# A change to a kernel

A Trainium2 kernel in raw Bass. Each change is traced through the code before it is run; then its result is given, and at the end why.

## The inputs

The reference program's inputs, by name, type and shape:

~~~text
x: float32 [2, 512, 128]
ctx_1024: float32 [2, 77, 128]
L0_xattn_in_proj_w: float32 [384, 128]
L0_xattn_in_proj_b: float32 [384]
L0_xattn_out_w: float32 [128, 128]
L0_xattn_out_b: float32 [128]
L0_xattn_score_w: float32 [1, 128]
L0_xattn_score_b: float32 [1]
L1_xattn_WQ1: float32 [128, 128]
L1_xattn_WK1: float32 [128, 128]
L1_xattn_WV1: float32 [128, 128]
L1_xattn_WQ2: float32 [128, 128]
L1_xattn_WK2: float32 [128, 128]
L1_xattn_WV2: float32 [128, 128]
L1_xattn_W_ff1: float32 [128, 512]
L1_xattn_b_ff1: float32 [512]
L1_xattn_W_ff2: float32 [512, 128]
L1_xattn_b_ff2: float32 [128]
L1_xattn_g1: float32 [128]
L1_xattn_be1: float32 [128]
L1_xattn_g2: float32 [128]
L1_xattn_be2: float32 [128]
L1_xattn_g3: float32 [128]
L1_xattn_be3: float32 [128]
L2_xattn_ln1_g: float32 [128]
L2_xattn_ln1_b: float32 [128]
L2_xattn_sa_wq: float32 [128, 128]
L2_xattn_sa_bq: float32 [128]
L2_xattn_sa_wk: float32 [128, 128]
L2_xattn_sa_bk: float32 [128]
L2_xattn_sa_wv: float32 [128, 128]
L2_xattn_sa_bv: float32 [128]
L2_xattn_sa_wo: float32 [128, 128]
L2_xattn_sa_bo: float32 [128]
L2_xattn_ln2_g: float32 [128]
L2_xattn_ln2_b: float32 [128]
L2_xattn_ca_wq: float32 [128, 128]
L2_xattn_ca_bq: float32 [128]
L2_xattn_ca_wk: float32 [128, 128]
L2_xattn_ca_bk: float32 [128]
L2_xattn_ca_wv: float32 [128, 128]
L2_xattn_ca_bv: float32 [128]
L2_xattn_ca_wo: float32 [128, 128]
L2_xattn_ca_bo: float32 [128]
L2_xattn_ln3_g: float32 [128]
L2_xattn_ln3_b: float32 [128]
L2_xattn_fc1_w: float32 [128, 512]
L2_xattn_fc1_b: float32 [512]
L2_xattn_fc2_w: float32 [512, 128]
L2_xattn_fc2_b: float32 [128]
L3_xattn_ln1_g: float32 [128]
L3_xattn_ln1_b: float32 [128]
L3_xattn_ln2_g: float32 [128]
L3_xattn_ln2_b: float32 [128]
L3_xattn_ln3_g: float32 [128]
L3_xattn_ln3_b: float32 [128]
L3_xattn_a1_wq: float32 [128, 128]
L3_xattn_a1_wk: float32 [128, 128]
L3_xattn_a1_wv: float32 [128, 128]
L3_xattn_a1_wo: float32 [128, 128]
L3_xattn_a1_bo: float32 [128]
L3_xattn_a2_wq: float32 [128, 128]
L3_xattn_a2_wk: float32 [128, 128]
L3_xattn_a2_wv: float32 [128, 128]
L3_xattn_a2_wo: float32 [128, 128]
L3_xattn_a2_bo: float32 [128]
L3_xattn_ff_w1: float32 [128, 1024]
L3_xattn_ff_b1: float32 [1024]
L3_xattn_ff_w2: float32 [512, 128]
L3_xattn_ff_b2: float32 [128]
L3_xattn_d_q1: float32 [1]
L3_xattn_d_k1: float32 [1]
L3_xattn_d_v1: float32 [1]
L3_xattn_d_w1: float32 [1]
L3_xattn_d_q2: float32 [1]
L3_xattn_d_k2: float32 [1]
L3_xattn_d_v2: float32 [1]
L3_xattn_d_w2: float32 [1]
~~~

## The kernel

This version passes the check below. Parts that the changes do not touch are left out, as marked.

~~~python
from contextlib import ExitStack
import numpy as np
import concourse.bass as bass
from concourse import mybir
F32 = mybir.dt.float32
BF16 = mybir.dt.bfloat16
F16 = mybir.dt.float16
I16 = mybir.dt.int16
ALU = mybir.AluOpType
ACT = mybir.ActivationFunctionType
AX = mybir.AxisListType.X
P = 128
D = 128
B, N, M = 2, 512, 77
H = 16
DH = D // H
QB = N // P
T = B * QB
NT = B * N
U = B * H
TOPK = 10
FF = 512
FC = FF // P
# ... lines 24 to 30 left out
ONE_SCALE = float(np.float32(1.0) / np.sqrt(np.float32(D)))
COLUMNS = [("L0_xattn_in_proj_b", 2), ("L0_xattn_score_w", 1), ("L1_xattn_b_ff1", 4),
# ... lines 33 to 36 left out
           ("L3_xattn_ln3_g", 1), ("L3_xattn_ln3_b", 1), ("L3_xattn_ff_b1", 8),
# ... lines 38 to 46 left out
BIAS = {"L1.ff": "L1_xattn_b_ff2", "L2.ca0": "L2_xattn_sa_bo", "L2.co": "L2_xattn_ca_bo", "L2.ff": "L2_xattn_fc2_b",
        "L3.ca0": "L3_xattn_a1_bo", "L3.co": "L3_xattn_a2_bo", "L3.ff": "L3_xattn_ff_b2"}
# ... lines 49 to 61 left out
VW = DH + 1
def spare_row(v):
    return BAND - 1 - DH * v
FILLS = ((1, 0), (2,), (3,))
FILL_AT = {0: 2 * P, 1: 0, 2: 0, 3: 0}
ROUND_BEHIND, KEYS_BEHIND, VALUES_BEHIND = 3, 7, 8
# ... lines 68 to 74 stand in the diff
SCORE_SLOT = (2, 0, 1, 2, 0, 1, 1, 2) + (2, 0, 1, 2, 0, 1, 2, 0)
HIDDEN_1, OUTPUTS_1 = (2, 3, 4, 5), 6
HIDDEN_2, OUTPUTS_2 = (2, 3, 0, 1), 4
CROSS_GROUPS = [(0, 6), (6, 6), (12, 4)]
FLAT = H * M
FLAT_BLOCKS = -(-FLAT // P)
FLAT_SUMS_BEHIND, FLAT_ROUND_BEHIND, FLAT_KEYS_BEHIND, FLAT_VALUES_BEHIND = 2, 2, 4, 5
MAX_AT = 320
STOP = 3
def flat_pieces():
    for h in range(H):
        m = 0
        while m < M:
            block, p = divmod(h * M + m, P)
# ... lines 89 to 96 left out
def build(nc, ins, out, stop=99):
    ctx = ExitStack()
    with ctx:
# ... lines 100 to 102 left out
        families = {
            "one": (["L1.sa", "L1.ca"], dict(s=T, exp=T, t=T, pt=T, o=T, m=T, x=T)),
            "heads": (["L2.sa", "L2.ca"], dict(sc=0, max=4 * T, maxT=B * V, qs=B * V, s=8 * T, e=8 * T,
                                               pv=4 * T, o=B * V, ot=B * V, out=B * V)),
            "ints": (["L3.sa"], dict(s=PAIRS, nm=PAIRS, m=PAIRS, exp=2 * PAIRS, recip=PAIRS // 2, rounded=2 * PAIRS,
                                     pt=PAIRS, pv=PAIRS)),
            "cross": (["L3.ca"], dict(s=T, parts=T, mt=T, mtsb=T, sub=T, exp=T, recip=T, scaled=T, rounded=T, keys=T, pv=T, q=B)),
            "ff": (["L1.ff", "L2.ff", "L3.ff"], dict(h=B * FC, hid=B * FC)),
            "add": (["L1.ff", "L2.ca0", "L2.co", "L2.ff", "L3.ca0", "L3.co", "L3.ff"], dict(o=B, x=B, biased=B)),
            "postnorm": (["L1.ln1", "L1.ln2", "L1.ln3"], dict(xh=B, scaled=B, x=B)),
            "norm": (["L2.ln1", "L2.ln2", "L2.ln3", "L3.ln1", "L3.ln2", "L3.ln3"], dict(xh=B)),
# ... lines 114 to 119 left out
        def count(stage, signal):
            return shared.get(f"{stage}.{signal}", ("", 0))[1]
        def S(name):
            name = shared.get(name, (name, 0))[0]
            if name not in sems:
                sems[name] = ctx.enter_context(nc.semaphore(name.replace(".", "_")))
            return sems[name]
# ... lines 127 to 141 left out
        l3_w1, l3_w2 = sb("l3_w1", [P, 2 * FF]), sb("l3_w2", [P, FC, D])
# ... lines 143 to 157 left out
        xT = sb("xT", [P, NT])
        xh = sb("xh", [P, T, D])
# ... lines 160 to 164 left out
        hid = e_buf[:, :, :].rearrange("p a (c n) -> p (a c) n", n=NT)
# ... lines 166 to 203 left out
        l0_ao = sb("l0_ao", [TOPK, B, D])
# ... lines 205 to 226 left out
        ps = ctx.enter_context(nc.psum_tensor("ps", [P, 8, 512], F32))
        ps_flat = ps[:, :, :].rearrange("p b c -> p (b c)")
        def tile(a, i):
            return a[:, i * P:(i + 1) * P]
        def col(name, k=0):
            return cols[:, COL[name] + k:COL[name] + k + 1]
# ... lines 233 to 236 left out
        def half(a, i):
            return a[:, i * N:(i + 1) * N]
        def half_rows(a, i):
            return a[:, i * QB:(i + 1) * QB, :]
        def turned(n):
            return S(f"L3.turned{n % TURNING}"), 16 * (n // TURNING + 1)
        def bank_rows(k):
            return ps[:, k, :].rearrange("p (t d) -> p t d", d=D)
        x_dram = ins["x"].rearrange("b (t p) d -> p (b t) d", p=P)
        out_dram = out.rearrange("b (t p) d -> p (b t) d", p=P)
        ln_index = {}
        for layer in ("L1", "L2", "L3"):
            for k in range(3):
                ln_index[f"{layer}.ln{k + 1}"] = len(ln_index)
        def ln_turn(name, k):
            if name in ("L1.ln3", "L2.ln1"):
                return B * ln_index["L1.ln3"] + 2 * k + (1 if name == "L1.ln3" else 2)
            return B * ln_index[name] + k + 1
        states = [(name, k) for names in (("L1.sa",), ("L1.ca",), ("L1.ff",), ("L2.sa",), ("L2.ca0", "L2.ca"),
                                          ("L2.co", "L2.ff"), ("L3.sa",), ("L3.ca0", "L3.ca"), ("L3.co",), ("L3.ff",))
                  for k in range(B) for name in names]
        def state(name, k):
            return states.index((name, k)) + 1
        def turnings(name, k):
            return sum(other not in ("L1.sa", "L3.ca0", "L3.co") for other, _ in states[:state(name, k)])
        def pair_of(n):
            m, pair = divmod(n, 2)
            g, qb = divmod(m, QB)
            return pair, g // V, g % V, qb
        final, final_each = {0: ("L0.x", QB), 1: ("L1.ln3.x", 1), 2: ("L2.ff.x", 1)}.get(stop, ("L3.ff.x", 1))
        block = ctx.enter_context(nc.Block())
        @block.sync
        def _(sp):
            sp.dma_start(x[:, :, :], x_dram).then_inc(S("x.loaded"), 16)
            sp.dma_start(in_proj[:, 0:3, :], ins["L0_xattn_in_proj_w"].rearrange("(t p) d -> p t d", p=P)
                         ).then_inc(S("inproj.loaded"), 16)
            sp.dma_start(in_proj[:, 3, :], ins["L0_xattn_out_w"]).then_inc(S("inproj.loaded"), 16)
            sp.dma_start(ctx_rows[:, :, :], ins["ctx_1024"].rearrange("b m d -> m b d")).then_inc(S("ctx.loaded"), 16)
            sp.dma_start(col_rows[:, :], ins["columns"]).then_inc(S("cols.loaded"), 16)
            sp.dma_start(scalar_row[:, :], ins["scalars"]).then_inc(S("scalars.loaded"), 16)
            sp.dma_start(rows[:, :, :], ins["rows"]).then_inc(S("rows.loaded"), 16)
            for k in range(0, len(SQUARE), SQUARE_LOAD):
                n = min(SQUARE_LOAD, len(SQUARE) - k)
                sp.dma_start(wsq[:, k:k + n, :], ins["squares"][k:k + n].rearrange("n p d -> p n d")
                             ).then_inc(S("weights.loaded" if k else "ctxw.loaded"), 16)
            sp.dma_start(cos_t[:, :], rope_dram[0]).then_inc(S("rope.loaded"), 16)
            sp.dma_start(sin_t[:, :], rope_dram[1]).then_inc(S("rope.loaded"), 16)
            sp.dma_start(spread[:, :, :].rearrange("p n d -> p (n d)"), ins["spread"].broadcast_to([P, len(SPREAD) * D])
                         ).then_inc(S("spread.loaded"), 16)
            for w1, w2, n1, n2 in ((l1_w1, l1_w2, "L1_xattn_W_ff1", "L1_xattn_W_ff2"),
                                   (l2_w1, l2_w2, "L2_xattn_fc1_w", "L2_xattn_fc2_w"),
                                   (l3_w1, l3_w2, "L3_xattn_ff_w1", "L3_xattn_ff_w2")):
                sp.dma_start(w1[:, :], ins[n1]).then_inc(S("ffw.loaded"), 16)
                sp.dma_start(w2[:, :, :], ins[n2].rearrange("(c p) d -> p c d", p=P)).then_inc(S("ffw.loaded"), 16)
            sp.wait_ge(S("L3.vflat.base"), 1)
            sp.wait_ge(S("ctx.quant"), 2)
            for h, m, n, block, p in flat_pieces():
                sp.dma_start(v_flat[p:p + n, :, block, h * DH:(h + 1) * DH], vc3[m:m + n, :, h * DH:(h + 1) * DH]
                             ).then_inc(S("L3.vflat"), 16)
            if stop >= 3:
                for n in range(PAIRS):
                    done, value = turned(n)
                    sp.wait_ge(S("ints.rounded"), 2 * (n + 1))
                    if n >= TURNING:
                        sp.wait_ge(S("ints.pt"), n - TURNING + 1)
                    sp.dma_start_transpose(t_turned[n % TURNING].rearrange("p (c q) -> p c q", q=P),
                                           t_rows[n % TURNING].rearrange("p j n -> p (j n)")).then_inc(done, 16)
                for i in range(T):
                    done, value = turned(PAIRS + i)
                    sp.wait_ge(S("cross.rounded"), i + 1)
                    if i >= len(flat_turned):
                        sp.wait_ge(S("cross.keys"), i - len(flat_turned) + 1)
                    sp.dma_start_transpose(flat_turned[i % len(flat_turned)].rearrange("p (c q) -> p c q", q=P),
# ... lines 310 to 317 stand in the diff
                return pool.affine_select(out=m, in_=m if src is None else src, compare_op=op, fill=fill, base=base,
                                          pattern=pattern, channel_multiplier=mult)
            pool.memset(ident[:, :], 0.0).then_inc(S("const.base"), 1)
            pool.memset(ident16[:, :], 0.0).then_inc(S("const.base"), 1)
            pool.memset(no_weight[:, :], 0.0).then_inc(S("const.base"), 1)
            pool.memset(hide_q[:, :], 0.0).then_inc(S("const.base"), 1)
# ... lines 324 to 350 left out
            for v in range(V):
                pool.tensor_scalar(km2[:, :, v, :], kc2, band_mask[:, v:v + 1], 0.0, ALU.mult, ALU.add
                                   ).then_inc(S("ctx.masked"), 1)
                pool.tensor_scalar(k12[:, :, v, :], kc2, band_mask[:, v:v + 1], band_one[:, v:v + 1],
                                   ALU.mult, ALU.add).then_inc(S("ctx.masked"), 1)
# ... lines 356 to 359 left out
            def rstds_of(name, k):
                r = rstd[:, k * QB:(k + 1) * QB]
                pool.wait_ge(S("ln.mv"), ln_turn(name, k))
                pool.tensor_scalar(r, mv[:, k * QB:(k + 1) * QB, 1], EPS, None, ALU.add).then_inc(S("ln.ve"), 1)
# ... lines 364 to 370 left out
            def add_bias(name, free, k, halves):
                pool.wait_ge(S(free), count(*free.rsplit(".", 1)) + halves)
                bias = spread[:, SPREAD.index(BIAS[name]), :].unsqueeze(1).broadcast_to([P, QB, D])
                pool.tensor_tensor(half_rows(x, k), half_rows(x, k), bias, ALU.add).then_inc(S("add.biased"), 1)
            def by_cosines(side, src, k):
                pool.wait_ge(S("L2.sa.qk"), 2 * k + side + 1)
                pool.tensor_tensor(half(ta, side), half(src, k), cos_t[:, :], ALU.mult).then_inc(S("L2.sa.cos"), 1)
# ... lines 378 to 389 left out
            pool.wait_ge(S("spread.loaded"), 16)
            if stop >= 1:
# ... lines 392 to 398 left out
                for h in range(B):
                    rstds_of("L1.ln3", h)
                    if h and stop >= 2:
                        pool.wait_ge(S("rope.loaded"), 32)
# ... lines 403 to 431 left out
            def shift_pairs():
# ... lines 433 to 437 left out
                def rounded(n):
# ... lines 439 to 441 left out
                    for j in range(2):
                        c = 2 * (n % 8) + j
                        pool.tensor_scalar(t_rows[n % TURNING][:, j, :], e_ring[n % len(e_ring)][:, j, :],
                                          stats[:, 2, c:c + 1], 0.0, ALU.mult, ALU.add).then_inc(S("ints.rounded"), 1)
# ... lines 446 to 452 left out
            def flat_scaled():
                for i in range(T):
# ... lines 455 to 460 left out
                    pool.wait_ge(S("cross.recip"), i + 1)
                    pool.tensor_tensor(e, e, cr_rec[:, i % 4, :].unsqueeze(2).broadcast_to([P, H, M]), ALU.mult
                                       ).then_inc(S("cross.scaled"), 1)
            if stop >= 2:
# ... lines 465 to 467 left out
                if stop >= 3:
# ... lines 469 to 472 left out
                    pool.tensor_tensor(over_keys, hi, rest, ALU.add).then_inc(S("L3.over"), 1)
# ... lines 474 to 487 left out
        def _(pe):
            def turn_half(src, ready, k, each=1, bank=None):
                bank = k if bank is None else bank
                pe.wait_ge(S(ready), count(*ready.rsplit(".", 1)) + each * (k + 1))
                for t in range(QB):
                    mm = pe.transpose(ps[:, bank, t * P:(t + 1) * P], src[:, k * QB + t, :], ident[:, :])
                mm.then_inc(S("state.turned"), 1)
# ... lines 495 to 499 left out
            def qkv(name, wq, wk, wv, k):
                pe.wait_ge(S("state.T"), state(name, k))
# ... lines 502 to 507 left out
            def single_head():
                def width(i):
                    return (i % QB + 1) * P if i < T else M
                def scores(i):
                    if i >= 2:
                        pe.wait_ge(S("one.exp"), i - 1)
# ... lines 514 to 519 left out
                def turn(i):
                    pe.wait_ge(S("one.exp"), i + 1)
# ... lines 522 to 539 left out
                def queries(k):
                    pe.wait_ge(S("state.T"), state("L1.ca", k))
# ... lines 542 to 556 left out
                turn_half(xh, "L1.ln1.xh", 0)
# ... lines 558 to 565 left out
                turn_half(xh, "L1.ln1.xh", 1)
# ... lines 567 to 578 left out
                turn_half(xh, "L1.ln2.xh", 0)
# ... lines 580 to 582 left out
            def out_rows(name, w2, k, bank=4):
                pe.wait_ge(S("ff.hid"), count(name, "hid") + FC * (k + 1))
                for t in range(QB):
                    o = ps[:, bank + k, t * P:(t + 1) * P]
                    for c in range(FC):
                        mm = pe.matmul(o, tile(hid[:, c, :], k * QB + t), w2[:, c, :], start=(c == 0), stop=(c == FC - 1))
                mm.then_inc(S("add.o"), 1)
            def hidden_blocks(name, w1, banks, blocks):
                for n in blocks:
                    k, c = divmod(n, FC)
                    if c == 0:
                        pe.wait_ge(S("state.T"), state(name, k))
                    if n >= 4:
# ... lines 596 to 616 stand in the diff
                    o = ps[:, bank, t * P:(t + 1) * P]
                    mm = pe.matmul(o, tile(xT, k * QB + t), wo, start=True, stop=True)
                mm.then_inc(S(f"{name}.o"), 1)
            def causal_maxima():
                for g in range(B * V):
                    b, v = divmod(g, V)
# ... lines 623 to 641 left out
            def head_shifts(name, quads, groups, bank):
                pe.wait_ge(S("heads.max"), count(name, "max") + quads)
                for g in groups:
                    b, v = divmod(g, V)
# ... lines 646 to 654 left out
            def second_queries(k):
                pe.wait_ge(S("state.T"), state("L2.ca", k))
                project("L2.ca", W["L2_xattn_ca_wq"], k, 7).then_inc(S("L2.ca.q.mm"), 1)
            def second_swapped(k):
                pe.wait_ge(S("L2.ca.qraw"), k + 1)
                pe.matmul(ps[:, 7, :], swap[:, :], half(qT, k), start=True, stop=True).then_inc(S("L2.ca.swapped"), 1)
            def self_heads(between):
                def scores(m):
                    g, kb = divmod(m, QB)
                    b, v = divmod(g, V)
# ... lines 665 to 690 left out
                for m in range(last + PV_BEHIND):
                    if m < last:
                        scores(m)
                    if m >= PV_BEHIND:
                        outputs(m - PV_BEHIND)
                        g = (m - PV_BEHIND) // QB - 1
                        if (m - PV_BEHIND) % QB == 0 and g >= 0:
                            if g >= 1:
                                pe.wait_ge(S("heads.out"), count("L2.sa", "out") + g)
                            if g == V:
                                pe.wait_ge(S("add.x"), count("L2.ca0", "x") + 1)
                            if g == V + 1:
                                pe.wait_ge(S("state.T"), state("L2.ca", 0))
# ... lines 704 to 722 left out
            def cross_heads():
# ... lines 724 to 757 left out
                def first_maxima(part):
# ... lines 759 to 761 left out
                    if part < 2:
                        pe.wait_ge(S("heads.e"), count("L2.sa", "e") + 62 + part)
# ... lines 764 to 770 left out
                def rest():
# ... lines 772 to 844 left out
                    pe.wait_ge(S("add.x"), count("L2.co", "x") + 1)
# ... lines 846 to 854 left out
                    pe.wait_ge(S("state.T"), state("L2.ff", 0))
# ... lines 856 to 865 left out
            def cross():
                def scores(i):
                    if i >= 2:
                        pe.wait_ge(S("cross.exp"), i - 1)
# ... lines 870 to 872 left out
                    mm.then_inc(S("cross.s"), 1)
                def turned_maxima(i):
                    pe.wait_ge(S("cross.parts"), i + 1)
                    pe.matmul(ps[0:2 * H, 3 * (i % 2) + 2, MAX_AT:MAX_AT + P], max_parts[:, i % 4, :], ident16[:, :],
                              start=True, stop=True).then_inc(S("cross.mt"), 1)
# ... lines 878 to 883 left out
                def subtract(i):
                    pe.wait_ge(S("cross.mtsb"), i + 1)
# ... lines 886 to 889 left out
                    mm.then_inc(S("cross.sub"), 1)
                def outputs(i):
                    b, t = divmod(i, QB)
                    pe.wait_ge(S("cross.keys"), i + 1)
# ... lines 894 to 897 left out
                    mm.then_inc(S("cross.pv"), 1)
                def first():
                    pe.wait_ge(S("cross.q"), 1)
                    pe.wait_ge(S("ints.exp"), 2 * PAIRS)
# ... lines 902 to 904 left out
                def rest():
                    pe.wait_ge(S("L3.vflat"), 16 * len(list(flat_pieces())))
                    for i in range(2, T + FLAT_VALUES_BEHIND):
                        if i == QB:
                            queries(1, 7)
                            subtract(i - 1)
                            pe.wait_ge(S("cross.q"), B)
                        if i < T:
                            scores(i)
                        if 2 < i <= T and i != QB:
# ... lines 915 to 920 stand in the diff
                            turned_maxima(i)
                        if i == T:
                            project_half("L3.co", W["L3_xattn_a2_wo"], 0, 6)
                return first, turned_maxima, subtract, rest
            def queries(k, bank):
                pe.wait_ge(S("state.T"), state("L3.ca", k))
                project("L3.ca", W["L3_xattn_a2_wq"], k, bank).then_inc(S("L3.ca.q.mm"), 1)
            pe.wait_ge(S("const.made"), 7)
            pe.wait_ge(S("x.loaded"), 16)
# ... lines 930 to 933 left out
            pe.wait_ge(S("cols.loaded"), 16)
            pe.transpose(ps[:, 2, 0:NCOL], col_rows[:, :], ident[0:NCOL, 0:NCOL]).then_inc(S("cols.turned"), 1)
            pe.wait_ge(S("scalars.loaded"), 16)
            pe.matmul(ps[:, 2, 64:73], ones_row[:, :], scalar_row[:, :], start=True, stop=True
                      ).then_inc(S("cols.turned"), 1)
            pe.wait_ge(S("ctx.loaded"), 16)
# ... lines 940 to 942 left out
            pe.wait_ge(S("inproj.loaded"), 32)
# ... lines 944 to 947 left out
            pe.wait_ge(S("L0.xT"), B)
            for b in range(B):
                mm = pe.matmul(ps[0:2, 4, :], z3[:, 1 - b:3 - b], half(xT, b), start=(b == 0), stop=(b == 1))
# ... lines 951 to 953 left out
            pe.wait_ge(S("rows.loaded"), 16)
            pe.wait_ge(S("ctxw.loaded"), 16)
# ... lines 956 to 958 left out
            for layer, (wk, wv, bv) in enumerate(ctx_w):
                bank = (5, 6, 7, 0)[layer]
                pe.matmul(ps[:, bank, 0:B * M], wk, ctxT[:, :], start=True, stop=True)
                for b in range(B):
                    o = ps[0:M, bank, 160 + b * D:160 + (b + 1) * D]
# ... lines 964 to 1030 left out
            pe.wait_ge(S("weights.loaded"), 16 * ((len(SQUARE) - 1) // SQUARE_LOAD))
            if stop >= 1:
# ... lines 1033 to 1036 left out
                pe.wait_ge(S("ffw.loaded"), 96)
# ... lines 1038 to 1070 left out
            if stop >= 3:
# ... lines 1072 to 1074 left out
                def int_scores(n):
# ... lines 1076 to 1080 left out
                    if n >= 3:
                        pe.wait_ge(S("ints.exp"), 2 * (n - 2))
# ... lines 1083 to 1087 left out
                def int_outputs(n):
# ... lines 1089 to 1093 left out
                    if n == PAIRS // B:
                        pe.wait_ge(S("state.T"), state("L3.ca0", 0))
                    if n % (PAIRS // B) == 0:
                        for band in range(BANDS):
                            pe.matmul(ps[BAND * band:BAND * (band + 1), 7, :], no_weight[:, :], half(k_int, b),
# ... lines 1099 to 1107 left out
                first, turned_maxima, subtract, rest = cross()
                for n in range(PAIRS + VALUES_BEHIND):
# ... lines 1110 to 1113 left out
                    if n == PROJECTED_AT:
                        project_half("L3.ca0", W["L3_xattn_a1_wo"], 0, 6)
                    if n == TURNED_AT:
                        turn_half(xh, "L3.ln2.xh", 0, bank=6)
                    if n == QUERIES_AT:
                        queries(0, 6)
                    if n == CROSS_AT:
                        first()
                    if n == CROSS_AT + 1:
                        turned_maxima(0)
                    if n == CROSS_AT + 2:
                        subtract(0)
                    if n == CROSS_AT + 4:
                        turned_maxima(1)
# ... lines 1128 to 1136 stand in the diff
                act.activation(o, i, ACT.Copy).then_inc(S(sem), 1)
            def state_out(name, g=None, b=None, halves=range(B), bank=None):
                for k in halves:
                    act.wait_ge(S("state.turned"), turnings(name, k))
                    turned_at = k if bank is None else bank
                    if g is None:
                        copy(half(xT, k), ps[:, turned_at, :], "state.T")
                    else:
                        act.activation(half(xT, k), ps[:, turned_at, :], ACT.Identity, scale=g, bias=b
                                       ).then_inc(S("state.T"), 1)
            def project_out(dst, mm, bank, sem, bias=None, halves=range(B)):
                for k in halves:
                    act.wait_ge(S(mm), k + 1)
                    if bias is None:
                        copy(half(dst, k), ps[:, bank + k, :], sem)
                    else:
                        act.activation(half(dst, k), ps[:, bank + k, :], ACT.Identity, bias=bias).then_inc(S(sem), 1)
            def single_head():
                def width(i):
                    return (i % QB + 1) * P if i < T else M
                def exps(i):
# ... lines 1158 to 1161 left out
                    act.activation(e_buf[:, i % 2, 0:width(i)], ps[:, 2 + i % 2, 0:width(i)], ACT.Exp,
                                   bias=stats[:, 1, at:at + 1], scale=ONE_SCALE, accum_out=stats[:, 2, at:at + 1]
                                   ).then_inc(S("one.exp"), 1)
# ... lines 1165 to 1176 left out
                state_out("L1.ca", col("L1_xattn_g1"), col("L1_xattn_be1"), [0])
# ... lines 1178 to 1183 left out
                state_out("L1.ca", col("L1_xattn_g1"), col("L1_xattn_be1"), [1])
# ... lines 1185 to 1192 left out
            def hidden(name, func, bias, banks, blocks):
                for n in blocks:
                    k, c = divmod(n, FC)
                    act.wait_ge(S("ff.h"), count(name, "h") + n + 1)
                    act.activation(half(hid[:, c, :], k), ps[:, banks[n % 4], :], func, bias=col(bias, c)
                                   ).then_inc(S("ff.hid"), 1)
# ... lines 1199 to 1220 left out
            def cross_exps():
                state_out("L2.ca0", halves=[1], bank=7)
                for n in range(2 * B * V):
# ... lines 1224 to 1235 left out
                    if n == 2 * V - 1:
                        state_out("L2.co", halves=[0], bank=7)
                third_state(0)
            def cross():
                def rounded(i):
                    act.wait_ge(S("cross.scaled"), i + 1)
                    if i >= len(flat_rows):
                        act.wait_ge(*turned(PAIRS + i - len(flat_rows)))
                    act.activation(flat_rows[i % len(flat_rows)][:, 0:FLAT], flat_e[i % len(flat_e)], ACT.Identity,
                                   scale=sders[:, DW2:DW2 + 1]).then_inc(S("cross.rounded"), 1)
                def maxima_out(i):
                    act.wait_ge(S("cross.mt"), i + 1)
                    copy(max_turned[:, i % 2, :], ps[0:2 * H, 3 * (i % 2) + 2, MAX_AT:MAX_AT + P], "cross.mtsb")
                def exps(i):
                    act.wait_ge(S("cross.sub"), i + 1)
                    if i >= len(flat_e):
                        act.wait_ge(S("cross.rounded"), i - len(flat_e) + 1)
# ... lines 1253 to 1255 left out
                    ins.then_inc(S("cross.exp"), 1)
# ... lines 1257 to 1263 left out
                for i in range(3, T + FLAT_ROUND_BEHIND):
                    if i <= T:
                        exps(i - 1)
                    if i == QB - 1:
                        state_out("L3.ca", col("L3_xattn_ln2_g"), col("L3_xattn_ln2_b"), [1], 7)
                    if i < T:
                        maxima_out(i)
# ... lines 1271 to 1277 stand in the diff
            def outputs_out(b):
                act.wait_ge(S("ints.pv"), PAIRS // B * (b + 1))
                act.activation(half(xT, b), ps[:, 7, :], ACT.Identity, scale=sders[:, 10:11]).then_inc(S("state.T"), 1)
            for k in range(B):
                act.wait_ge(S("L0.turned"), k + 1)
                copy(half(xT, k), ps[:, k, :], "L0.xT")
# ... lines 1284 to 1286 left out
            for layer, bias in enumerate((col("L0_xattn_in_proj_b", 1), None, col("L2_xattn_ca_bk"), None)):
                act.wait_ge(S("ctx.mm"), layer + 1)
                bank = (5, 6, 7, 0)[layer]
                src, values = ps[:, bank, 0:B * M], ps[0:M, bank, 160:160 + B * D]
# ... lines 1291 to 1308 left out
            act.activation(l0_p, l0_p, ACT.Exp, scale=HEAD_SCALE).then_inc(S("L0.exp"), 1)
# ... lines 1310 to 1313 left out
            for b in range(B):
                copy(l0_ao[:, b, :], ps[0:TOPK, 7 - 2 * b, 0:D], "L0.ao")
            if stop >= 1:
# ... lines 1317 to 1319 left out
                hidden("L1.ff", ACT.Relu, "L1_xattn_b_ff1", HIDDEN_1, range(FC))
                state_out("L1.ff", col("L1_xattn_g2"), col("L1_xattn_be2"), [1])
                hidden("L1.ff", ACT.Relu, "L1_xattn_b_ff1", HIDDEN_1, range(FC, B * FC))
            if stop >= 2:
                for k in range(B):
                    state_out("L2.sa", col("L2_xattn_ln1_g"), col("L2_xattn_ln1_b"), [k])
                    act.wait_ge(S("L2.sa.q.mm"), k + 1)
                    act.activation(half(qT, k), ps[:, 2 + k, :], ACT.Identity, scale=HEAD_SCALE, bias=bq_scaled[:, :]
                                   ).then_inc(S("L2.sa.qk"), 1)
                    project_out(kT, "L2.sa.k.mm", 4, "L2.sa.qk", col("L2_xattn_sa_bk"), [k])
# ... lines 1330 to 1340 left out
                state_out("L2.co", halves=[1], bank=7)
                hidden("L2.ff", ACT.Gelu_apprx_tanh, "L2_xattn_fc1_b", HIDDEN_2, range(2, FC))
                third_state(1)
                hidden("L2.ff", ACT.Gelu_apprx_tanh, "L2_xattn_fc1_b", HIDDEN_2, range(FC, B * FC))
            if stop >= 3:
                state_out("L3.sa", col("L3_xattn_ln1_g"), col("L3_xattn_ln1_b"))
                for n in range(PAIRS):
# ... lines 1348 to 1350 left out
                    for j in range(2):
                        c = 2 * (n % 8) + j
                        act.activation(e_ring[n % len(e_ring)][:, j, :], ps[:, 2 * (n % 3) + j, :], ACT.Exp,
                                       bias=stats[:, 1, c:c + 1], scale=sders[:, 8:9],
                                       accum_out=stats[:, 3, c:c + 1]).then_inc(S("ints.exp"), 1)
                    if n == PAIRS // B + VALUES_BEHIND - 2:
                        outputs_out(0)
# ... lines 1358 to 1368 stand in the diff
                    act.activation(gel[:, n % 2, :], ps[:, HIDDEN[2 * (n % 2) + 1], :], ACT.Gelu,
                                   bias=col("L3_xattn_ff_b1", FC + c)).then_inc(S("L3.ff.gel"), 1)
        @block.vector
        def _(dve):
            own = [0]
            def then(ins):
# ... lines 1375 to 1377 left out
            def moments(name, k, ready, each):
                dve.wait_ge(S(ready), count(*ready.rsplit(".", 1)) + each * (k + 1))
                for t in range(k * QB, (k + 1) * QB):
                    ins = dve.bn_stats(st[:, t, :], x[:, t, :])
                then(ins)
                for t in range(k * QB, (k + 1) * QB):
                    ins = dve.bn_aggr(mv[:, t, :], st[:, t, :])
                ins.then_inc(S("ln.mv"), 1)
            def normal(name, k, to=None):
                dve.wait_ge(S("ln.rstd"), ln_turn(name, k))
                for t in range(k * QB, (k + 1) * QB):
                    ins = dve.tensor_scalar(xh[:, t, :], x[:, t, :], mv[:, t, 0:1], rstd[:, t:t + 1],
                                            ALU.subtract, ALU.mult)
                ins.then_inc(S(f"{name}.xh"), 1)
                if to is not None:
                    dve.wait_ge(S(f"{name}.xh"), count(name, "xh") + k + 1)
                    dve.tensor_tensor(half_rows(x, k), half_rows(xh, k),
                                      spread[:, to, :].unsqueeze(1).broadcast_to([P, QB, D]), ALU.mult
                                      ).then_inc(S(f"{name}.scaled"), 1)
            def norm(name, ready, each, to=None):
                for k in range(B):
                    moments(name, k, ready, each)
                for k in range(B):
                    normal(name, k, to)
            def stats_of(ready, k, tiles):
                dve.wait_ge(S(ready), count(*ready.rsplit(".", 1)) + k + 1)
                for t in tiles:
# ... lines 1405 to 1410 left out
            def cross_queries(k, bank):
                dve.wait_ge(S("L3.ca.q.mm"), k + 1)
                quantise(half(q_int, k), ps[:, bank, :], half(ta, k), sders[:, DQ2:DQ2 + 1]).then_inc(S("L3.ca.q"), 1)
            def add_to_x(name, bank, halves=range(B)):
                for k in halves:
                    dve.wait_ge(S(f"{name}.o"), count(name, "o") + k + 1)
                    dve.wait_ge(S(f"{name}.biased"), count(name, "biased") + k + 1)
                    dve.tensor_tensor(half_rows(x, k), bank_rows(bank + k), half_rows(x, k), ALU.add
                                      ).then_inc(S(f"{name}.x"), 1)
            def single_head():
# ... lines 1421 to 1429 left out
                def added(i):
# ... lines 1431 to 1435 left out
                    dve.wait_ge(S("one.exp"), i + 1)
                    then(dve.reciprocal(stats[:, 3, at:at + 1], stats[:, 2, at:at + 1]))
                    dve.wait_ge(S("one.o"), i + 1)
                    dve.scalar_tensor_tensor(x[:, at, :], ps[:, 6 + i % 2, 0:P], stats[:, 3, at:at + 1], x[:, at, :],
                                             ALU.mult, ALU.add).then_inc(S("one.x"), 1)
# ... lines 1441 to 1474 left out
            def rotate(dst, raw, swapped, scale, sem, turn):
# ... lines 1476 to 1478 left out
                dve.tensor_tensor(half(dst[0], dst[1]), a, b, ALU.add).then_inc(S(sem), 1)
# ... lines 1480 to 1485 left out
            def head_shift(name, g, bank):
                b, v = divmod(g, V)
                dve.wait_ge(S("heads.maxT"), count(name, "maxT") + g + 1)
                dve.scalar_tensor_tensor(q_shift[:, b, v, :], half(qT, b), band_mask[:, v:v + 1], ps[:, bank, :],
                                         ALU.mult, ALU.add).then_inc(S("heads.qs"), 1)
# ... lines 1491 to 1519 left out
            def cross_heads():
# ... lines 1521 to 1581 left out
                add_to_x("L2.co", 5, [1])
                moments("L2.ln3", 1, "L2.co.x", 1)
                normal("L2.ln3", 1)
            def cross():
# ... lines 1586 to 1589 left out
                def maxima(i):
                    pair = cr_pair[:, i % 4, :, :]
                    m, less = (pair[:, :, k] for k in range(2))
                    first, second = (max_parts[:, i % 4, k * H:(k + 1) * H] for k in range(2))
                    dve.wait_ge(S("cross.s"), i + 1)
# ... lines 1595 to 1597 left out
                    with nc.allow_low_precision(reason="the two parts of an integer of 17 bits"):
                        then(dve.tensor_reduce(first, m.unsqueeze(2), AX, ALU.max))
                        then(dve.tensor_reduce(less, first.unsqueeze(2), AX, ALU.max, negate=True))
                        dve.tensor_reduce(second, pair, AX, ALU.add).then_inc(S("cross.parts"), 1)
                def recips(i):
                    dve.wait_ge(S("cross.exp"), i + 1)
                    then(dve.tensor_reduce(cr_sum[:, i % 4, :], by_head(flat_e[i % len(flat_e)]), AX, ALU.add))
                    dve.reciprocal(cr_rec[:, i % 4, :], cr_sum[:, i % 4, :]).then_inc(S("cross.recip"), 1)
                def keys(i):
                    dve.wait_ge(*turned(PAIRS + i))
                    if i >= len(flat_keys):
                        dve.wait_ge(S("cross.pv"), i - len(flat_keys) + 1)
                    dve.tensor_scalar(flat_keys[i % len(flat_keys)], flat_turned[i % len(flat_turned)], QMAX, None,
                                      ALU.min).then_inc(S("cross.keys"), 1)
                def rest():
                    for i in range(2, T + FLAT_KEYS_BEHIND):
                        if i == 2:
                            add_to_x("L3.ca0", 6, [1])
                            moments("L3.ln2", 1, "L3.ca0.x", 1)
                        if 2 < i < T + FLAT_SUMS_BEHIND:
                            recips(i - FLAT_SUMS_BEHIND)
                        if i == QB:
                            cross_queries(1, 7)
                        if i < T:
                            maxima(i)
                        if i == 2:
                            normal("L3.ln2", 1)
                        if i == T + 1:
# ... lines 1626 to 1634 stand in the diff
                              ).then_inc(S("bands.made"), 1)
            for v in range(V):
                ins = dve.tensor_reduce(band_one[:, v:v + 1],
                                        ident[:, :].rearrange("p (j c) -> p j c", c=BAND)[:, :, spare_row(v)],
                                        AX, ALU.add)
            ins.then_inc(S("bands.made"), 1)
# ... lines 1641 to 1647 left out
            dve.tensor_copy(z3[:, 1:2], col("L0_xattn_score_w")).then_inc(S("L0.z3"), 1)
            dve.tensor_scalar(bq_scaled[:, :], col("L2_xattn_sa_bq"), HEAD_SCALE, None, ALU.mult)
# ... lines 1650 to 1656 left out
            then(dve.tensor_scalar(l0_sc, ps[0:2, 4, :], scalars[0:2, SCORE_B:SCORE_B + 1], None, ALU.add))
# ... lines 1658 to 1664 left out
            then(dve.tensor_tensor_scan(l0_left, l0_sc, l0_zero, 0.0, ALU.add, ALU.add))
# ... lines 1666 to 1673 left out
            then(dve.tensor_reduce(kept[:, :], onehot[:, :, :, :].rearrange("p b t r -> p (b t) r"), AX, ALU.add))
            then(dve.tensor_scalar(kept[:, :], kept[:, :], -1.0, 1.0, ALU.mult, ALU.add))
            for b in range(B):
                dve.wait_ge(S("L0.taken"), b + 1)
                dve.scalar_tensor_tensor(half(xT, b), ps[:, (2, 5)[b], :], 0.0, half(xT, b), ALU.is_equal, ALU.mult
                                         ).then_inc(S("L0.kept"), 1)
            dve.wait_ge(S("L0.q.mm"), 1)
            then(dve.tensor_scalar(l0_q[:, :], ps[:, 4, 64:64 + B * TOPK], col("L0_xattn_in_proj_b"), None, ALU.add))
# ... lines 1682 to 1692 left out
            dve.wait_ge(S("L0.exp"), 1)
# ... lines 1694 to 1697 left out
            dve.wait_ge(S("rope.loaded"), 32)
# ... lines 1699 to 1704 left out
            dve.tensor_tensor(kc2, ta2, tb2, ALU.add).then_inc(S("ctx.rope"), 1)
# ... lines 1706 to 1717 left out
            quantise(vc3[:, :, :].rearrange("p b d -> p (b d)"), vc[:, 3, :, :].rearrange("p b d -> p (b d)"),
                     tb[0:M, 0:B * D], sders[0:M, DV2:DV2 + 1]).then_inc(S("ctx.quant"), 1)
            for b in range(B):
                dve.wait_ge(S("L0.putT"), b + 1)
                dve.wait_ge(S("L0.kept"), b + 1)
                dve.tensor_tensor(half(xT, b), ps[:, b, :], half(xT, b), ALU.add).then_inc(S("state.T"), 1)
            def put_rows(b):
                dve.wait_ge(S("L0.put"), b + 1)
                for t in range(QB):
                    n = b * QB + t
                    dve.scalar_tensor_tensor(x[:, n, :], x[:, n, :], kept[:, n:n + 1], ps[:, b, t * P:(t + 1) * P],
                                             ALU.mult, ALU.add).then_inc(S("L0.x"), 1)
# ... lines 1730 to 1733 left out
            if stop >= 1:
                for k in range(B):
                    dve.wait_ge(S("L1.sa.v.mm"), k + 1)
                    dve.tensor_copy(half_rows(v_rows, k), bank_rows(6 + k)).then_inc(S("L1.sa.v"), 1)
                dve.wait_ge(S("spread.loaded"), 16)
# ... lines 1739 to 1746 left out
            if stop >= 2:
                for k in range(B):
                    for side, src in enumerate((qT, kT)):
# ... lines 1750 to 1753 left out
                        dve.tensor_tensor(half(src, k), a, b, ALU.add).then_inc(S("L2.sa.rope"), 1)
# ... lines 1755 to 1774 left out
            if stop >= 3:
# ... lines 1776 to 1833 left out
                def recips(m):
                    s, r = (stats[:, k, 4 * (m % 4):4 * (m % 4) + 4] for k in (3, 2))
                    dve.wait_ge(S("ints.exp"), 4 * (m + 1))
# ... lines 1837 to 1844 left out
                cross_maxima, cross_recips, rest = cross()
                for n in range(PAIRS + KEYS_BEHIND):
# ... lines 1847 to 1854 left out
                    if n == ADDED_AT:
                        add_to_x("L3.ca0", 6, [0])
                    if n in (ADDED_AT + 1, ADDED_AT + 2):
                        t = 2 * (n - ADDED_AT - 1)
                        stats_of("L3.ca0.x", 0, (t, t + 1))
                    if n == ADDED_AT + 3:
                        means_of(0)
                    if n in (TURNED_AT - 2, TURNED_AT - 1):
                        dve.wait_ge(S("ln.rstd"), ln_turn("L3.ln2", 0))
                        for t in (2 * (n - TURNED_AT + 2), 2 * (n - TURNED_AT + 2) + 1):
                            ins = dve.tensor_scalar(xh[:, t, :], x[:, t, :], mv[:, t, 0:1], rstd[:, t:t + 1],
                                                    ALU.subtract, ALU.mult)
                        if n == TURNED_AT - 1:
                            ins.then_inc(S("L3.ln2.xh"), 1)
                    if n == QUERIES_AT + 2:
                        dve.wait_ge(S("L3.ca.q.mm"), 1)
                        then(dve.tensor_scalar(half(ta, 0), ps[:, 6, :], sders[:, DQ2:DQ2 + 1], MAGIC, ALU.mult, ALU.add))
                    if n == QUERIES_AT + 3:
                        then(dve.tensor_scalar(half(ta, 0), half(ta, 0), MAGIC - ZERO_POINT, MAGIC + QMAX - ZERO_POINT,
                                               ALU.max, ALU.min))
                    if n == QUERIES_AT + 4:
                        dve.tensor_scalar(half(q_int, 0), half(ta, 0), MAGIC, None, ALU.subtract).then_inc(S("L3.ca.q"), 1)
                    if n == CROSS_AT:
                        cross_maxima(0)
                    if n == CROSS_AT + 2:
# ... lines 1880 to 1895 stand in the diff
    nc = bacc.Bacc("TRN2", target_bir_lowering=False, num_devices=1)
    a = {name: np.ascontiguousarray(value) for name, value in inputs.items()}
    columns = [a["L0_xattn_in_proj_b"][0:2 * P]] + [a[name] for name, _ in COLUMNS[1:]]
    rows = [a["L0_xattn_in_proj_b"][2 * P:3 * P]] + [a[name] for name in ROWS[1:]]
    given = {name: a[name] for name in ("x", "ctx_1024", "L0_xattn_in_proj_w", "L0_xattn_out_w", "L1_xattn_W_ff1",
                                        "L1_xattn_W_ff2", "L2_xattn_fc1_w", "L2_xattn_fc2_w", "L3_xattn_ff_w1",
# ... lines 1902 to 1912 left out
    out = nc.dram_tensor("out_0", (B, N, D), F32, kind="ExternalOutput").ap()
# ... lines 1914 to 1916 left out
~~~

## The check

Each version is built for the chip and then run in the instruction-level simulator with its race detector on. The run must end, and the outputs must be finite and agree with the reference within bounds. A version can fail by a data race, a semaphore race, a deadlock, NaN or inf, wrong values, a read of memory that it has not written, or a refusal by the build. The simulator fills memory that was never written with NaN and refuses most reads of bytes that still belong to an earlier tile.

## Change 1, to the kernel above

~~~diff
--- before.py
+++ after.py
@@ -68,7 +68,7 @@
 TURNING = 5
 PAIRS = 2 * B * V * QB
 PROJECTED_AT, ADDED_AT, RSTD_AT, TURNED_AT, QUERIES_AT, CROSS_AT = 40, 40, 44, 48, 50, PAIRS + 2
-HIDDEN = (2, 3, 6, 7)
+HIDDEN = (0, 1, 2, 3)
 PV_BEHIND = 2
 FIRST_STATE_AT, FIRST_PROJECTED_AT, FIRST_TURNED_AT, FIRST_QUERIES_AT, FIRST_SWAPPED_AT = 19, 20, 24, 27, 28
 MAX_SLOT = (1, 2, 0, 1, 2, 0, 1, 2) + (2, 0, 0, 1, 2, 0, 1, 2)
@@ -310,8 +310,14 @@
                                            flat_rows[i % len(flat_rows)]).then_inc(done, 16)
             for k in range(B):
                 sp.wait_ge(S(final), count(*final.rsplit(".", 1)) + final_each * (k + 1))
-                sp.dma_start(half_rows(out_dram, k), half_rows(x, k)).then_inc(S("out.stored"), 16)
-            sp.wait_ge(S("out.stored"), 16 * B)
+                if stop >= 3 and k == B - 1:
+                    sp.dma_start(out_dram[:, T - 2:T, :], x[:, T - 2:T, :]).then_inc(S("out.stored"), 16)
+                else:
+                    sp.dma_start(half_rows(out_dram, k), half_rows(x, k)).then_inc(S("out.stored"), 16)
+                if stop >= 3 and k == 0:
+                    sp.wait_ge(S("L3.ff.part"), 1)
+                    sp.dma_start(out_dram[:, QB:T - 2, :], x[:, QB:T - 2, :]).then_inc(S("out.stored"), 16)
+            sp.wait_ge(S("out.stored"), 16 * (B + 1 if stop >= 3 else B))
         @block.gpsimd
         def _(pool):
             def select(m, pattern, base, mult, fill, op, src=None):
@@ -596,21 +602,24 @@
                         pe.wait_ge(S("ff.hid"), count(name, "hid") + n - 3)
                     pe.matmul(ps[:, banks[n % 4], :], tile(w1, c), half(xT, k), start=True, stop=True
                               ).then_inc(S("ff.h"), 1)
-            def gated_feed_forward(name, w1, w2):
-                pe.wait_ge(S("ffw.loaded"), 96)
-                for n in range(B * FC):
-                    k, c = divmod(n, FC)
-                    if n == FC - 1:
-                        turn_half(xh, "L3.ln3.xh", 1)
-                    if c == 0:
-                        pe.wait_ge(S("state.T"), state(name, k))
-                    if n >= 2:
-                        pe.wait_ge(S("ff.hid"), count(name, "hid") + n - 1)
-                    pe.matmul(ps[:, HIDDEN[2 * (n % 2)], :], tile(w1, c), half(xT, k), start=True, stop=True)
-                    pe.matmul(ps[:, HIDDEN[2 * (n % 2) + 1], :], tile(w1, FC + c), half(xT, k), start=True, stop=True
-                              ).then_inc(S("ff.h"), 1)
-                for k in range(B):
-                    out_rows(name, w2, k)
+            def gated(n):
+                k, c = divmod(n, FC)
+                if n == 0:
+                    pe.wait_ge(S("cross.exp"), T)
+                if c == 0:
+                    pe.wait_ge(S("state.T"), state("L3.ff", k))
+                if n >= 2:
+                    pe.wait_ge(S("ff.hid"), count("L3.ff", "hid") + n - 1)
+                pe.matmul(ps[:, HIDDEN[2 * (n % 2)], :], tile(l3_w1, c), half(xT, k), start=True, stop=True)
+                pe.matmul(ps[:, HIDDEN[2 * (n % 2) + 1], :], tile(l3_w1, FC + c), half(xT, k), start=True, stop=True
+                          ).then_inc(S("ff.h"), 1)
+            def gated_outputs(k, tiles, bank):
+                pe.wait_ge(S("ff.hid"), count("L3.ff", "hid") + FC * (k + 1))
+                for t in tiles:
+                    for c in range(FC):
+                        mm = pe.matmul(ps[:, bank, t * P:(t + 1) * P], tile(hid[:, c, :], k * QB + t), l3_w2[:, c, :],
+                                       start=(c == 0), stop=(c == FC - 1))
+                return mm
             def project_half(name, wo, k, bank):
                 pe.wait_ge(S("state.T"), state(name, k))
                 for t in range(QB):
@@ -915,6 +924,10 @@
                             subtract(i - 1)
                         if i == QB - 1:
                             turn_half(xh, "L3.ln2.xh", 1, bank=7)
+                        if i == T + FLAT_VALUES_BEHIND - 1:
+                            turn_half(xh, "L3.ln3.xh", 0, bank=6)
+                            pe.wait_ge(S("ffw.loaded"), 96)
+                            gated(0)
                         if i >= FLAT_VALUES_BEHIND:
                             outputs(i - FLAT_VALUES_BEHIND)
                         if i < T:
@@ -1128,9 +1141,17 @@
                 subtract(1)
                 project_half("L3.ca0", W["L3_xattn_a1_wo"], 1, 7)
                 rest()
-                turn_half(xh, "L3.ln3.xh", 0)
+                gated(1)
                 project_half("L3.co", W["L3_xattn_a2_wo"], 1, 5)
-                gated_feed_forward("L3.ff", l3_w1, l3_w2)
+                gated(2)
+                gated(3)
+                gated_outputs(0, (0, 1), 4)
+                turn_half(xh, "L3.ln3.xh", 1, bank=7)
+                gated_outputs(0, (2, 3), 4).then_inc(S("add.o"), 1)
+                for n in range(FC, B * FC):
+                    gated(n)
+                gated_outputs(1, (0, 1), 5).then_inc(S("L3.ff.first"), 1)
+                gated_outputs(1, (2, 3), 6).then_inc(S("add.o"), 1)
         @block.scalar
         def _(act):
             def copy(o, i, sem):
@@ -1271,7 +1292,6 @@
                     if i == T:
                         cross_out(0)
                     rounded(i - FLAT_ROUND_BEHIND)
-                cross_out(1)
             def cross_out(b):
                 act.wait_ge(S("cross.pv"), QB * (b + 1))
                 act.activation(half(xT, b), ps[:, 6 + b, :], ACT.Identity, scale=sders[:, 11:12]).then_inc(S("state.T"), 1)
@@ -1358,11 +1378,13 @@
                     if n == TURNED_AT:
                         state_out("L3.ca", col("L3_xattn_ln2_g"), col("L3_xattn_ln2_b"), [0], 6)
                 cross()
-                state_out("L3.ff", col("L3_xattn_ln3_g"), col("L3_xattn_ln3_b"), [0])
+                state_out("L3.ff", col("L3_xattn_ln3_g"), col("L3_xattn_ln3_b"), [0], 6)
                 for n in range(B * FC):
                     c = n % FC
-                    if n == FC - 2:
-                        state_out("L3.ff", col("L3_xattn_ln3_g"), col("L3_xattn_ln3_b"), [1])
+                    if n == 1:
+                        cross_out(1)
+                    if n == FC:
+                        state_out("L3.ff", col("L3_xattn_ln3_g"), col("L3_xattn_ln3_b"), [1], 7)
                     act.wait_ge(S("L3.ff.h"), count("L3.ff", "h") + n + 1)
                     if n >= 2:
                         act.wait_ge(S("L3.ff.hid"), count("L3.ff", "hid") + n - 1)
@@ -1626,9 +1648,10 @@
                             add_to_x("L3.co", 6, [0])
                             stats_of("L3.co.x", 0, range(QB))
                             means_of(0)
+                        if i == T + FLAT_SUMS_BEHIND:
+                            normal("L3.ln3", 0)
                         if i >= FLAT_KEYS_BEHIND:
                             keys(i - FLAT_KEYS_BEHIND)
-                    normal("L3.ln3", 0)
                 return maxima, recips, rest
             dve.wait_ge(S("const.made"), 7)
             dve.tensor_reduce(band_mask[:, :], head_mask[:, :].rearrange("p (j v) -> p v j", v=V), AX, ALU.add
@@ -1880,16 +1903,29 @@
                         cross_maxima(1)
                 cross_recips(0)
                 rest()
-                add_to_x("L3.co", 4, [1])
-                moments("L3.ln3", 1, "L3.co.x", 1)
-                for n in range(B * FC):
+                def gate(n):
                     k, c = divmod(n, FC)
-                    if n == 1:
-                        normal("L3.ln3", 1)
                     dve.wait_ge(S("L3.ff.gel"), n + 1)
                     dve.scalar_tensor_tensor(half(hid[:, c, :], k), ps[:, HIDDEN[2 * (n % 2)], :], col("L3_xattn_ff_b1", c),
                                              gel[:, n % 2, :], ALU.add, ALU.mult).then_inc(S("L3.ff.hid"), 1)
-                add_to_x("L3.ff", 4)
+                gate(0)
+                gate(1)
+                add_to_x("L3.co", 4, [1])
+                moments("L3.ln3", 1, "L3.co.x", 1)
+                gate(2)
+                gate(3)
+                normal("L3.ln3", 1)
+                gate(4)
+                add_to_x("L3.ff", 4, [0])
+                for n in range(FC + 1, B * FC):
+                    gate(n)
+                dve.wait_ge(S("L3.ff.first"), 1)
+                dve.wait_ge(S("L3.ff.biased"), count("L3.ff", "biased") + 2)
+                dve.tensor_tensor(x[:, QB:T - 2, :], ps[:, 5, 0:2 * P].rearrange("p (t d) -> p t d", d=D),
+                                  x[:, QB:T - 2, :], ALU.add).then_inc(S("L3.ff.part"), 1)
+                dve.wait_ge(S("L3.ff.o"), count("L3.ff", "o") + B)
+                dve.tensor_tensor(x[:, T - 2:T, :], ps[:, 6, 2 * P:4 * P].rearrange("p (t d) -> p t d", d=D),
+                                  x[:, T - 2:T, :], ALU.add).then_inc(S("L3.ff.x"), 1)
 def kernel(**inputs):
     import concourse.bacc as bacc
     from concourse.bass_utils import run_bass_kernel_spmd as run
~~~

### Trace

1. The diff, hunk by hunk.
 - `HIDDEN` goes from banks (2, 3, 6, 7) to (0, 1, 2, 3).
 - SP: the last half of `x` is stored in two pieces, with a new wait on `L3.ff.part`. `out.stored` is expected at 16 * 3.
 - PE: `gated_feed_forward` becomes `gated(n)` and `gated_outputs(k, tiles, bank)`, with a new wait on `cross.exp`.
 - PE `rest()`: at i == T + FLAT_VALUES_BEHIND - 1, turning of `L3.ln3.xh` half 0 into bank 6, then `gated(0)`, both ahead of `outputs`.
 - PE tail: `gated(1)`, `project_half("L3.co", ..., 1, 5)`, further gated blocks, outputs in banks 4, 5, 6, half 1 turned in bank 7.
 - ACT: `cross_out(1)` leaves `cross()` and stands in the feed-forward loop at n == 1. `state_out("L3.ff", ...)` reads bank 6 for half 0 and bank 7 for half 1, the latter at n == FC.
 - DVE: `normal("L3.ln3", 0)` moves into the loop of `rest()` at i == T + FLAT_SUMS_BEHIND. The gate loop is unrolled around the adds, and the last half is added in two pieces.

2. Constants: B = 2, N = 512, QB = 4, T = 8, FF = 512, FC = 4. FLAT_SUMS_BEHIND = 2, FLAT_ROUND_BEHIND = 2, FLAT_KEYS_BEHIND = 4, FLAT_VALUES_BEHIND = 5. PE `rest()` runs i = 2..12, ACT's cross loop i = 3..9, DVE `rest()` i = 2..11.

3. Is half 0 of `xh` ready for the turning at i = 12? DVE at i = 9 does `add_to_x("L3.co", 6, [0])`, then `stats_of` and `means_of`. At i = 10 it does `normal("L3.ln3", 0)` after waiting `ln.rstd` from Pool, then `keys(6)`, and at i = 11 `keys(7)`. None of this waits on PE work at i = 12. `add_to_x` needs `project_half("L3.co", ..., 0, 6)`, issued at i = 8. The transpose can start.

4. Is bank 6 free then? It held head outputs of b = 0, read by `cross_out(0)`, then the projection, read by `add_to_x`. `normal` needs statistics of that sum, and the transpose waits `L3.ln3.xh`. The chain closes bank 6.

5. What does `gated(0)` wait for? With n = 0: `cross.exp` >= T, then, as c == 0, `pe.wait_ge(S("state.T"), state("L3.ff", k))` with k = 0; the n >= 2 wait is skipped. `cross.exp` reaches 8 in ACT's `exps(7)`, at i = 8, before this point matters. The `state.T` wait needs numbers.

6. `state(name, k)` is `states.index((name, k)) + 1`, and `states` is built with names outermost, then k, then name. Counting: L1.sa takes 1-2, L1.ca 3-4, L1.ff 5-6, L2.sa 7-8. The pair L2.ca0 and L2.ca takes 9-12, and L2.co with L2.ff takes 13-16. L3.sa takes 17-18, and L3.ca0 with L3.ca takes 19-22. Then `("L3.co",)` takes 23 and 24, and `("L3.ff",)` takes 25 and 26. So `gated(0)` needs `state.T` at 25. No hunk alters `states`; its line stands as in the earlier kernel.

7. Which increments reach 25? L3.co 0 is `cross_out(0)`, at i == T in ACT's cross loop: value 23. The cross loop ends after `rounded(7)`, and the hunk deletes the `cross_out(1)` that followed. ACT next runs `state_out("L3.ff", ..., [0], 6)`.
 - Its wait is `turnings("L3.ff", 0)` on `state.turned`. That counts entries of states[:25] outside L1.sa, L3.ca0 and L3.co, so L3.co does not enter, and the turning of step 3 supplies the last one.
 - It increments `state.T` to 24, not 25.

8. Where is the 25th? ACT then enters `for n in range(B * FC)`. For n = 0 neither `n == 1` nor `n == FC` holds, so it waits `act.wait_ge(S("L3.ff.h"), count("L3.ff", "h") + n + 1)`. The family "ff" makes that the shared `ff.h`, and the first L3 increment is the second matmul of `gated(0)`. `cross_out(1)`, which would be the 25th, stands at n == 1, behind that wait.

9. Could another instruction raise `state.T` meanwhile? The printed incrementers are DVE's L0 adds (the two L1.sa entries), `state_out`, `cross_out` and `outputs_out`, one per entry of `states`. The earlier count works out exactly: `project_half` for L3.co 1 waits 24, served by `cross_out(1)` as 24th, and L3.ff 0 then 25th. No spare increment is seen. The ACT lines left out are untouched by the diff.

10. Could `cross_out(1)` be met anyway? It waits `cross.pv` >= 8, and `outputs(7)` comes at i = 12 after `gated(0)` on PE's queue. PE holds at the `state.T` wait for 25, while ACT holds at `ff.h`. Each waits for the other on every schedule. DVE stops in `gate(0)` at `L3.ff.gel`, and SP's final stores never start. This is a cycle with no way out.

11. Had the numbering followed the new order, would `project_half("L3.co", ..., 1, 5)` still be guarded? It waits 24, which `state_out` for L3.ff 0 already supplies, so it could read half 1 of `xT` before `cross_out(1)` has written it. That is a second fault of the same cause, but PE never gets there.

12. Remaining places, briefly.
 - Banks 0-3 for `HIDDEN`: scores are guarded by `cross.exp` >= T; bank 2 also serves the maxima transfer at 320, read before `cross.exp`. The full score bank map stands in lines left out.
 - `add.o`: one increment from each half's last `gated_outputs`, matching `count + 1` and `count + B`.
 - `L3.ff.x`: one per half, as `final_each` is 1; `out.stored` collects three DMAs, 48.
 - `L3.ff.first` guards bank 5 tiles 0-1, and bank 6 columns 256-511 are guarded by `add.o`.
 - The half-1 adds take one PSUM and one SBUF input, which the Trainium skill's PSUM page allows for VectorE.
 None of these produces an earlier fault.

13. Weighing: the wait in `gated(0)` for 25 against the ACT sequence giving 24 is certain on every schedule, and it comes before the out-of-order read of step 11 could occur. The forecast is that the run stops with PE on `state.T` and ACT on `ff.h`: a deadlock.

Verdict before the run: it deadlocks (chance of passing: 3 in 100).

### Result

The version deadlocked.

~~~text
DeadlockException: Deadlock detected!
simulate(): machine quiescent with 49 timeline(s) still parked — deadlock:
  core 0 I-1024: parked on SemWait { wait: SyncWait { sync_type: semaphore, id: 133, ant_name: Some("ln_mv"), wait_mode: sem_ge_imm, wait_value: Some(18), wait_reg: None }, receive_overhead_ns: 35 }
  core 0 I-308: parked on SemWait { wait: SyncWait { sync_type: semaphore, id: 123, ant_name: Some("add_x"), wait_mode: sem_ge_imm, wait_value: Some(13), wait_reg: None }, receive_overhead_ns: 0 }
  core 0 I-3796: parked on SemWait { wait: SyncWait { sync_type: semaphore, id: 188, ant_name: Some("state_T"), wait_mode: sem_ge_imm, wait_value: Some(25), wait_reg: None }, receive_overhead_ns: 29 }
[cut]
~~~

## Trying a fix

Steps 6 to 8 found it: `I-3796`, parked on `state_T` at 25, is PE in `gated(0)`. `ln_mv` 18 and `add_x` 13 wait downstream; the list is cut. Interleaving `L3.co` and `L3.ff` in `states` also restores the guard of step 11.

~~~diff
--- before.py
+++ after.py
@@ -254,5 +254,5 @@
             return B * ln_index[name] + k + 1
         states = [(name, k) for names in (("L1.sa",), ("L1.ca",), ("L1.ff",), ("L2.sa",), ("L2.ca0", "L2.ca"),
-                                          ("L2.co", "L2.ff"), ("L3.sa",), ("L3.ca0", "L3.ca"), ("L3.co",), ("L3.ff",))
+                                          ("L2.co", "L2.ff"), ("L3.sa",), ("L3.ca0", "L3.ca"), ("L3.co", "L3.ff"))
                   for k in range(B) for name in names]
         def state(name, k):
~~~

`gated(0)` now waits for 24, which `state_out` supplies; the second `L3.co` projection waits for 25 from `cross_out(1)`, and `gated(4)` for 26. `turnings` keeps its values, since it leaves `L3.co` out. A remaining risk is that `gate(0)` writes `hid`, a view of `e_buf`, with no order against `outputs(7)`; left-out lines decide whether their buffers overlap. The printed waits otherwise close, so a pass is likely. Chance of passing: 88 in 100.

The patched version passed the check.

The pass, in the simulator and not on a chip, confirms that the new numbering cures the fault: `gated(0)` waits for 24. No wait is added and no part of the change is given up. The forecast left the overlap of `hid` with the buffers of `outputs(7)` to left-out lines; the run showed no such race. No hunk was tested alone, so the bank moves are not proven singly.

## Why change 1 failed

A wait on a counting semaphore counts increments and does not name one, so wait values taken from a list mean what the list says only where it follows the order of the increments. `states` is that list. Before the change, ACT ran `cross_out(1)` at the end of `cross()`, before `state_out` for L3.ff, as separate groups demand. The change moved `cross_out(1)` behind ACT's first wait on `L3.ff.h` and left the list as it was. The code decides the case; a chip would hang too (not run): the Trainium skill's page on debugging hangs names unsatisfiable semaphore waits as a cause.

The trace in hindsight. The forecast was right, and by the real cause: steps 6 to 8 and 10 hold and decide it.

Step 11 is false where it says "Had the numbering followed the new order" and then "it waits 24, which `state_out` for L3.ff 0 already supplies". In the new order L3.co 1 is 25, which `cross_out(1)` supplies, so the read is guarded. The 24 belongs to the old numbering.

Step 12 left the score bank map to lines left out; the pass of the patched version supports it only in the simulator.

To carry over. When a change moves an increment of a shared counting semaphore past another, recount every wait value derived from the list that numbers them, and check that no increment a wait counts on stands, directly or through other engines, behind work that the waiter does only after that wait.
